# A change to a kernel

A Trainium2 kernel in Tile for eight cores. Each change is traced through the code before it is run; then its result is given, and at the end why.

## The reference

~~~python
import numpy as np
import jax
import jax.numpy as jnp
def _softmax(x, axis=-1):
    return jax.nn.softmax(x, axis=axis)
def _gelu(x):
    return jax.nn.gelu(x, approximate=True)
def _silu(x):
    return jax.nn.silu(x)
def _sigmoid(x):
    return jax.nn.sigmoid(x)
def _layernorm(x, axis=-1, eps=1e-05):
    m = jnp.mean(x, axis=axis, keepdims=True)
    v = jnp.var(x, axis=axis, keepdims=True)
    return (x - m) / jnp.sqrt(v + eps)
def _scatter_add(tgt, idx, src, axis=0):
    return tgt.at[idx].add(src)
def _segment_sum(src, seg, n):
    return jax.ops.segment_sum(src, seg, n)
kernel_name = 'mk_adaln_d1_jaxref_r4_555c22'
def setup_float32(seed: int=0):
    np.random.seed(seed)
    _w = jnp.asarray
    def _L0_attn_setup():
        import jax, jax.numpy as jnp
        import numpy as np
        N_HEADS = 16
        D_HEAD = 128
        D_MODEL = 512
        MAXLEN = 512
        key = jax.random.key(0)
        ks = jax.random.split(key, 9)
        b, t = (2, 512)
        hd = N_HEADS * D_HEAD
        init = 0.02
        return {'x': jax.random.normal(ks[0], (b, t, D_MODEL), dtype=jnp.float32), 'Wq': jax.random.normal(ks[1], (D_MODEL, hd), dtype=jnp.float32) * init, 'bq': jnp.zeros((hd,), dtype=jnp.float32), 'Wk': jax.random.normal(ks[2], (D_MODEL, hd), dtype=jnp.float32) * init, 'bk': jnp.zeros((hd,), dtype=jnp.float32), 'Wv': jax.random.normal(ks[3], (D_MODEL, hd), dtype=jnp.float32) * init, 'bv': jnp.zeros((hd,), dtype=jnp.float32), 'Wo': jax.random.normal(ks[4], (hd, D_MODEL), dtype=jnp.float32) * init, 'bo': jnp.zeros((D_MODEL,), dtype=jnp.float32)}
    _L0_attn_in = _L0_attn_setup()
    def _L0_ffn_setup():
        import jax, jax.numpy as jnp
        import numpy as np
        B, S, H = (2, 256, 512)
        E, K, F = (8, 2, 352)
        N_SHARED = 2
        FS = F * N_SHARED
        ROUTED_SCALE = 1.0
        def _swiglu_mlp(x, wg, wu, wd):
            return jax.nn.silu(x @ wg.T) * (x @ wu.T) @ wd.T
        key = jax.random.key(0)
        ks = jax.random.split(key, 8)
        def w(k, shape, fan_in):
            return jax.random.normal(k, shape, jnp.float32) * (1.0 / np.sqrt(fan_in))
        return {'hidden_states': jax.random.normal(ks[0], (B, S, H), jnp.float32), 'gate_weight': w(ks[1], (E, H), H), 'w_gate': w(ks[2], (E, F, H), H), 'w_up': w(ks[3], (E, F, H), H), 'w_down': w(ks[4], (E, H, F), F), 'sw_gate': w(ks[5], (FS, H), H), 'sw_up': w(ks[6], (FS, H), H), 'sw_down': w(ks[7], (H, FS), FS)}
    _L0_ffn_in = _L0_ffn_setup()
    _L0_c = _w((lambda *s: np.random.randn(*s).astype(np.float32) * 0.05)(4, 512))
    _L0_wmod = _w((lambda *s: np.random.randn(*s).astype(np.float32) * 0.05)(512, 6 * 512) * 512 ** (-0.5))
    _d = {'L0_attn_x': _L0_attn_in['x'], 'L0_attn_Wq': _L0_attn_in['Wq'], 'L0_attn_bq': _L0_attn_in['bq'], 'L0_attn_Wk': _L0_attn_in['Wk'], 'L0_attn_bk': _L0_attn_in['bk'], 'L0_attn_Wv': _L0_attn_in['Wv'], 'L0_attn_bv': _L0_attn_in['bv'], 'L0_attn_Wo': _L0_attn_in['Wo'], 'L0_attn_bo': _L0_attn_in['bo'], 'L0_ffn_gate_weight': _L0_ffn_in['gate_weight'], 'L0_ffn_w_gate': _L0_ffn_in['w_gate'], 'L0_ffn_w_up': _L0_ffn_in['w_up'], 'L0_ffn_w_down': _L0_ffn_in['w_down'], 'L0_ffn_sw_gate': _L0_ffn_in['sw_gate'], 'L0_ffn_sw_up': _L0_ffn_in['sw_up'], 'L0_ffn_sw_down': _L0_ffn_in['sw_down'], 'L0_c': _L0_c, 'L0_wmod': _L0_wmod}
    _x0 = _d['L0_attn_x']
    _d['L0_attn_x'] = jax.random.normal(jax.random.fold_in(jax.random.key(0), 1), (4, 512, 512), dtype=_x0.dtype)
    del _x0
    return _d
def reference_float32(L0_attn_x, L0_attn_Wq, L0_attn_bq, L0_attn_Wk, L0_attn_bk, L0_attn_Wv, L0_attn_bv, L0_attn_Wo, L0_attn_bo, L0_ffn_gate_weight, L0_ffn_w_gate, L0_ffn_w_up, L0_ffn_w_down, L0_ffn_sw_gate, L0_ffn_sw_up, L0_ffn_sw_down, L0_c, L0_wmod):
    def _L0_attn_ref(x, Wq, bq, Wk, bk, Wv, bv, Wo, bo):
        import jax, jax.numpy as jnp
        import numpy as np
        N_HEADS = 16
        D_HEAD = 128
        D_MODEL = 512
        MAXLEN = 512
        b, t, _ = x.shape
        h, dh = (N_HEADS, D_HEAD)
        scale = 1.0 / np.sqrt(dh).astype(np.float32)
        q = (x @ Wq + bq).reshape(b, h, t, dh)
        k = (x @ Wk + bk).reshape(b, t, h, dh).transpose(0, 2, 3, 1)
        v = (x @ Wv + bv).reshape(b, t, h, dh).transpose(0, 2, 1, 3)
        logits = jnp.einsum('bhtd,bhds->bhts', q, k) * scale
        mask = jnp.triu(jnp.full((t, t), -jnp.inf, dtype=x.dtype), k=1)
        weights = jax.nn.softmax(logits + mask, axis=-1)
        out = jnp.einsum('bhts,bhsd->bhtd', weights, v)
        out = out.transpose(0, 2, 1, 3).reshape(b, t, h * dh)
        return out @ Wo + bo
    def _L0_ffn_ref(hidden_states, gate_weight, w_gate, w_up, w_down, sw_gate, sw_up, sw_down):
        import jax, jax.numpy as jnp
        import numpy as np
        B, S, H = (2, 256, 512)
        E, K, F = (8, 2, 352)
        N_SHARED = 2
        FS = F * N_SHARED
        ROUTED_SCALE = 1.0
        def _swiglu_mlp(x, wg, wu, wd):
            return jax.nn.silu(x @ wg.T) * (x @ wu.T) @ wd.T
        b, s, h = hidden_states.shape
        x = hidden_states.reshape(-1, h)
        T = x.shape[0]
        logits = x.astype(jnp.float32) @ gate_weight.astype(jnp.float32).T
        scores = jax.nn.softmax(logits, axis=-1)
        topk_w, topk_idx = jax.lax.top_k(scores, K)
        topk_w = topk_w / (jnp.sum(topk_w, axis=-1, keepdims=True) + 1e-20)
        topk_w = topk_w * ROUTED_SCALE
        cw = jnp.zeros((T, E), jnp.float32).at[jnp.arange(T)[:, None], topk_idx].add(topk_w)
        g = jax.nn.silu(jnp.einsum('th,efh->tef', x, w_gate)) * jnp.einsum('th,efh->tef', x, w_up)
        expert_out = jnp.einsum('tef,ehf->teh', g, w_down)
        y = jnp.einsum('te,teh->th', cw, expert_out).reshape(b, s, h)
        y = y + _swiglu_mlp(x, sw_gate, sw_up, sw_down).reshape(b, s, h)
        return y
    x = L0_attn_x
    mod = (_silu(L0_c) @ L0_wmod).reshape(L0_c.shape[0], 6, 1, -1)
    sa, ca, ga, sb, cb, gb = (mod[:, 0], mod[:, 1], mod[:, 2], mod[:, 3], mod[:, 4], mod[:, 5])
    ga = (2 * (ga >= 0) - 1) * jnp.maximum(jnp.abs(ga), 0.25)
    gb = (2 * (gb >= 0) - 1) * jnp.maximum(jnp.abs(gb), 0.25)
    h = _layernorm(x, axis=-1) * (1 + ca) + sa
    x = x + ga * _L0_attn_ref(h, L0_attn_Wq, L0_attn_bq, L0_attn_Wk, L0_attn_bk, L0_attn_Wv, L0_attn_bv, L0_attn_Wo, L0_attn_bo)
    h = _layernorm(x, axis=-1) * (1 + cb) + sb
    x = x + gb * _L0_ffn_ref(h, L0_ffn_gate_weight, L0_ffn_w_gate, L0_ffn_w_up, L0_ffn_w_down, L0_ffn_sw_gate, L0_ffn_sw_up, L0_ffn_sw_down)
    return x
_drawn_inputs = setup_float32
def setup_float32(seed=0):
    import zlib
    import numpy as np
    out = dict(_drawn_inputs(seed))
    spreads = {'L0_attn_bq': (0.0, 0.8),
     'L0_attn_bk': (0.0, 0.8),
     'L0_attn_bv': (0.0, 0.309),
     'L0_attn_bo': (0.0, 0.29)}
    factors = {'L0_attn_Wq': 8.0, 'L0_attn_Wk': 8.0, 'L0_attn_Wv': 4.167}
    for name, (base, spread) in spreads.items():
        noise = np.random.default_rng([zlib.crc32(name.encode()), seed]).standard_normal(out[name].shape)
        drawn = base * np.exp(spread * noise) if base else spread * noise
        out[name] = jnp.asarray(drawn.astype(out[name].dtype))
    for name, factor in factors.items():
        out[name] = (out[name] * factor).astype(out[name].dtype)
    return out
def setup_inputs():
    return {k: jnp.asarray(v).astype(jnp.bfloat16) for k, v in setup_float32(0).items()}
def reference(**inputs):
    out = reference_float32(**{k: v.astype(jnp.float32) for k, v in inputs.items()})
    return jax.tree.map(lambda v: v.astype(jnp.bfloat16), out)
~~~

## The kernel

This version passes the check below. Parts that the changes do not touch are left out, as marked.

~~~python
from contextlib import ExitStack
import concourse.bass as bass
from concourse import mybir
from concourse.libnrt import PhysicalAddress, get_dma_mask_from_physical, logical_to_physical_core_id
BF = mybir.dt.bfloat16
F32 = mybir.dt.float32
I32 = mybir.dt.int32
ACT = mybir.ActivationFunctionType
ALU = mybir.AluOpType
AX = mybir.AxisListType
PSUM = bass.MemoryType.PSUM
ALL = [list(range(8))]
MESH = ("core_a", "core_b", "hbm")
P = 128
def phys_of(arm, rank):
    lg = arm.logical - arm.logical % 8 + rank
    return logical_to_physical_core_id(lg, arm.node_id_4, trn_type="TRN2")
def route(arm, rank):
    phys = phys_of(arm, rank)
    pa = PhysicalAddress.from_phys(phys, node_id=arm.node_id_4)
    return dict(pid=pa.pnc, routing_id=pa.rid, dma_engine_mask=get_dma_mask_from_physical(arm.pa.phys, phys))
def engines(arm, src, dst):
    return bin(get_dma_mask_from_physical(phys_of(arm, src), phys_of(arm, dst))).count("1")
def input_shard_spec():
    return {
# ... lines 26 to 40 left out
def kernel(tc, ins, outs):
# ... lines 42 to 44 left out
    wq_d, wk_d, wv_d, wo_d = (ins["L0_attn_" + k] for k in ("Wq", "Wk", "Wv", "Wo"))
    bq_d, bk_d, bv_d, bo_d = (ins["L0_attn_" + k] for k in ("bq", "bk", "bv", "bo"))
    gw_d = ins["L0_ffn_gate_weight"]
    wmod_d, c_d = ins["L0_wmod"], ins["L0_c"]
    pid_s = nc.sync.partition_id()
    pid_v = nc.vector.partition_id()
    pid_g = nc.gpsimd.partition_id()
    SC = 1.0 / (128.0 ** 0.5)
    with ExitStack() as top:
        top.enter_context(tc.manual_schedule())
        pool = lambda name, bufs=1, **k: top.enter_context(tc.tile_pool(name=name, bufs=bufs, **k))
        per = pool("per")
        dram = pool("drm", space=bass.MemoryType.DRAM)
        w8 = pool("w8")
# ... lines 59 to 67 left out
        gu = [[per.tile([P, 8, 2, 440], BF, name="gu%d%d" % (a, z)) for z in range(2)] for a in range(2)]
        wd = per.tile([P, 8, 3, 512], BF, name="wd")
        wdr = dram.tile([8, 56, 512], BF, name="wdr")
        grow = dram.tile([1, 512], F32, name="grow")
        cwr = dram.tile([1, 1024], BF, name="cwr")
        recd = dram.tile([4, 512, 512], BF, name="recd")
        wdc = per.tile([112, 4, 512], BF, name="wdc")
        ident = per.tile([P, P], BF, name="ident")
        maskb = per.tile([P, 512], BF, name="maskb")
        gab = per.tile([P, 512], F32, name="gab")
        gbb = per.tile([P, 512], F32, name="gbb")
        modc = per.tile([P, 16], F32, name="modc")
        col, sg = (per.tile([P, 4], F32, name=nm) for nm in ("col", "sg"))
        hl = per.tile([P, 2, 4], BF, name="hl")
        gwT = per.tile([P, 4, 8], BF, name="gwT")
        sc2 = per.tile([P, 4, 2], BF, name="sc2")
        mh = per.tile([P, 1], F32, name="mh")
        kT = per.tile([P, 8, 512], BF, name="kT")
        vv = per.tile([P, 4, 1024], BF, name="vv")
        kTp = per.tile([P, 8, 512], BF, name="kTp")
        vvp = per.tile([P, 4, 1024], BF, name="vvp")
        qT = per.tile([P, 16, 32, 8], BF, name="qT")
        oT = per.tile([P, 16, 256], BF, name="oT")
        xp = per.tile([P, 2, 512], BF, name="xp")
        bor = per.tile([1, 512], BF, name="bor")
        one1 = per.tile([1, P], BF, name="one1")
        cxs = ExitStack()
        late = []
        def flush():
            while late:
                late.pop(0)()
        class Unit:
            def __init__(self, pr, u):
                self.pr, self.u = pr, u
                self.kk, self.vv = (kT, vv) if pr < 4 else (kTp, vvp)
                self.ib = 1 if u else 0
                self.heads = (2 * pr, 2 * pr + 1) if u == 0 else (2 * pr + u - 1,)
                self.nz = len(self.heads)
                self.w = 512 if u else 256
            def logits(self):
                w = self.w
                self.s = s = pA.tile([P, 512], F32, name="s", tag="a")
                for z, h in enumerate(self.heads):
                    nc.tensor.matmul(s[:, z * w:(z + 1) * w], lhsT=qT[:, h, self.ib * 16:(self.ib + 1) * 16, :].rearrange("p a b -> p (a b)"),
                                     rhs=self.kk[:, h % 8, 0:w], start=True, stop=True)
            def rowmax(self):
                self.nm = sp.tile([P, 2], F32, name="nm", tag="nm")
                w = self.w
                for z in range(self.nz):
                    x = self.s[:, z * w:(z + 1) * w]
                    nc.vector.tensor_tensor_reduce(out=x, in0=x, in1=maskb[:, 512 - w:512], scale=-1.0, scalar=3e38, op0=ALU.add, op1=ALU.min,
                                                   accum_out=self.nm[:, z:z + 1])
            def exps(self):
                self.sm = sp.tile([P, 2], F32, name="sm", tag="sm")
                self.p = px_.tile([P, 512], BF, name="p", tag="p")
                w = self.w
                for z in range(self.nz):
                    nc.scalar.activation(self.p[:, z * w:(z + 1) * w], self.s[:, z * w:(z + 1) * w], ACT.Exp, scale=-1.0, bias=self.nm[:, z:z + 1], accum_out=self.sm[:, z:z + 1])
            def recip(self):
                self.rs = sp.tile([P, 2], F32, name="rs", tag="rs")
                nc.vector.reciprocal(self.rs[:, 0:self.nz], self.sm[:, 0:self.nz])
            def diag(self):
                self.dg = dp.tile([P, 2, P], BF, name="dg", tag="dg")
                for z in range(self.nz):
                    nc.vector.tensor_scalar(out=self.dg[:, z, :], in0=ident[:], scalar1=self.rs[:, z:z + 1], scalar2=None, op0=ALU.mult)
            def turn(self):
                self.t = pT.tile([P, 512], F32, name="t", tag="t")
                self.blocks, at = [], 0
                for q in range(4):
                    f = 64 if (q + 1) * P % self.w == 0 else 0
                    nc.tensor.matmul(self.t[:, at:at + P - f], lhsT=self.p[:, q * P:(q + 1) * P], rhs=self.dg[:, q * P // self.w, f:P], start=True, stop=True)
                    self.blocks.append((f, at, at + P - f))
                    at += P - f
            def turned(self, copy):
                self.ts = px_.tile([P, 448], BF, name="ts", tag="ts")
                n = self.blocks[-1][2]
                copy(self.ts[:, 0:n], self.t[:, 0:n])
            def values(self):
                nsb = self.w // P
                if self.u < 2:
                    Unit.o = pO.tile([P, 2, P], F32, name="o", tag="o")
                for z, h in enumerate(self.heads):
                    for sb in range(nsb):
                        f, a0, a1 = self.blocks[z * nsb + sb]
                        nc.tensor.matmul(Unit.o[:, h % 2, f:P], lhsT=self.vv[:, sb, (h % 8) * P:(h % 8 + 1) * P], rhs=self.ts[:, a0:a1],
                                         start=(sb == 0), stop=(sb == nsb - 1))
            def valued(self):
                if self.u != 1:
                    nc.scalar.copy(oT[:, 2 * self.pr:2 * self.pr + 2, self.ib * P:(self.ib + 1) * P], Unit.o[:])
        with ExitStack() as ph1:
            ppool = lambda name, bufs=1, **k: ph1.enter_context(tc.tile_pool(name=name, bufs=bufs, **k))
            b4 = ppool("b4")
            e = ppool("early")
            cT = e.tile([P, 4], BF, name="cT")
            with nc.allow_non_contiguous_dma(reason="small"):
                nc.scalar.dma_start(out=cT[:], in_=c_d[0].rearrange("(n p) -> p n", p=P))
                bkc = e.tile([P, 8], BF, name="bkc")
                bqc = e.tile([P, 8], BF, name="bqc")
            xs = bab.tile([P, 4, 512], BF, name="xs", tag="bA")
# ... lines 167 to 170 left out
            def load_wm(g, tag):
                w = (bab if tag == "bB" else b4).tile([P, 4, 512], BF, name="wm%d" % g, tag=tag)
                nc.sync.dma_start(out=w[:], in_=wmv[:, :, g * 512:(g + 1) * 512])
                return w
            wm0 = load_wm(0, "bB")
            wm1 = load_wm(1, "bC")
            wk = w8.tile([P, 4, 1024], BF, name="wk", tag="wA")
            wv = w8.tile([P, 4, 1024], BF, name="wv", tag="wB")
            wq = w8.tile([P, 4, 1024], BF, name="wq", tag="wC")
# ... lines 180 to 192 left out
            it = e.tile([P, 1], I32, name="it")
            it2 = e.tile([P, 1], I32, name="it2")
            nc.gpsimd.iota(it[:], pattern=[[0, 1]], base=0, channel_multiplier=1)
            si = e.tile([P, 256], BF, name="si")
# ... lines 197 to 199 left out
            heat = pY.tile([P, 512], F32, name="heat", tag="y")
            def warm(n):
                for _ in range(n):
                    nc.tensor.matmul(heat[:], lhsT=zero[:, 0:P], rhs=zero, start=True, stop=True)
            warm(10)
            cf = e.tile([P, 4], F32, name="cf")
            ce = e.tile([P, 4], F32, name="ce")
            stats = e.tile([P, 4, 6], F32, name="stats")
            mv = e.tile([P, 4, 2], F32, name="mv")
            rstd = e.tile([P, 4], F32, name="rstd")
            xn = b4.tile([P, 4, 512], BF, name="xn", tag="bD")
            hT = e.tile([P, 4, 512], BF, name="hT")
            def mod_parts(w, pool, tag):
                ps = pool.tile([P, 4, 2], F32, name="pmc", tag=tag)
                for m in range(4):
                    for k in range(4):
                        nc.tensor.matmul(ps[:, m, :], lhsT=w[:, k, m * P:(m + 1) * P], rhs=sc2[:, k, :], start=(k == 0), stop=(k == 3))
                return ps
            def mod_cols(w, slot, plus1):
                ps = mod_parts(w, pO, "o")
                dst = modc[:, slot * 4:slot * 4 + 4]
                def evac():
                    nc.vector.tensor_reduce(out=dst, in_=ps[:], axis=AX.X, op=ALU.add)
                    if plus1:
                        nc.vector.tensor_scalar(out=dst, in0=dst, scalar1=plus1, scalar2=None, op0=ALU.add)
                return evac
            def mod_rows(w, dst, half, pool, tag, row=None):
                ps = mod_parts(w, pool, tag)
                def signs():
                    nc.vector.tensor_reduce(out=col[:], in_=ps[:], axis=AX.X, op=ALU.add)
                    nc.vector.tensor_scalar(out=sg[:], in0=col[:], scalar1=0.0, scalar2=0.5, op0=ALU.is_ge, op1=ALU.subtract)
                    nc.vector.scalar_tensor_tensor(out=col[:], in0=col[:], scalar=2.0, in1=sg[:], op0=ALU.mult, op1=ALU.mult)
# ... lines 232 to 246 left out
                bc = pool.tile([P, 512], F32, name="bc", tag=tag)
                for m in range(4):
                    for q in range(2):
                        nc.tensor.matmul(bc[:, m * P:(m + 1) * P], lhsT=hl[:, q, m:m + 1].to_broadcast([P, P]), rhs=ident[:], start=(q == 0), stop=(q == 1))
                late.append(lambda: nc.scalar.copy(dst[:], bc[:]))
                yield
            if True:
                nc.scalar.activation(ce[:], cT[:], ACT.Tanh, scale=0.5)
                nc.gpsimd.tensor_scalar(out=ce[:], in0=ce[:], scalar1=0.5, scalar2=0.5, op0=ALU.mult, op1=ALU.add)
                nc.gpsimd.tensor_tensor(out=cf[:], in0=ce[:], in1=cT[:], op=ALU.mult)
                nc.gpsimd.tensor_copy(sc2[:, :, 0], cf[:])
                nc.gpsimd.tensor_tensor(out=sc2[:, :, 1], in0=cf[:], in1=sc2[:, :, 0], op=ALU.subtract)
                for z in range(2):
                    for n in (2 * z, 2 * z + 1):
# ... lines 261 to 263 left out
                    zz = slice(2 * z, 2 * z + 2)
                    nc.vector.tensor_scalar(out=rstd[:, zz], in0=mv[:, zz, 1], scalar1=1e-5, scalar2=None, op0=ALU.add)
                    nc.gpsimd.tensor_tensor(out=rstd[:, zz], in0=rstd[:, zz], in1=mh[:].to_broadcast([P, 2]), op=ALU.pow)
                warm(6)
                ev = [mod_cols(wm0, 0, 0.0)]
                warm(2)
                ev.append(mod_cols(wm1, 1, 1.0))
                for n in range(4):
                    nc.vector.tensor_scalar(out=xn[:, n, :], in0=xs[:, n, :], scalar1=mv[:, n, 0:1], scalar2=rstd[:, n:n + 1],
                                            op0=ALU.subtract, op1=ALU.mult)
                    if n > 1:
                        ev[n - 2]()
                for hc in range(4):
                    tp = (pT if hc < 2 else pA).tile([P, 512], BF, name="tp", tag="t" if hc < 2 else "a")
                    for n in range(4):
                        nc.tensor.transpose(tp[:, n * P:(n + 1) * P], xn[:, n, hc * P:(hc + 1) * P], ident[:])
                    if hc % 2 == 0:
                        nc.vector.tensor_scalar(out=hT[:, hc, :], in0=tp[:], scalar1=modc[:, 4 + hc:5 + hc], scalar2=modc[:, hc:hc + 1],
                                                op0=ALU.mult, op1=ALU.add)
                    else:
                        nc.scalar.activation(hT[:, hc, :], tp[:], ACT.Identity, bias=modc[:, hc:hc + 1], scale=modc[:, 4 + hc:5 + hc])
                nc.vector.tensor_scalar(out=it2[:], in0=it[:], scalar1=3, scalar2=3, op0=ALU.arith_shift_right, op1=ALU.logical_shift_left)
                tf = e.tile([P, 2], F32, name="tf")
                nc.vector.tensor_tensor(out=it2[:], in0=it2[:], in1=it[:], op=ALU.add)
                nc.vector.tensor_copy(tf[:, 0:1], it2[:])
                nc.vector.tensor_scalar(out=tf[:, 1:2], in0=tf[:, 0:1], scalar1=8.0, scalar2=None, op0=ALU.add)
                tj = e.tile([P, 1], F32, name="tj")
                nc.vector.tensor_copy(tj[:], tf[:, bass.ds(pid_v % 2, 1)])
                nc.vector.tensor_scalar(out=maskb[:, 256:512], in0=si[:], scalar1=tj[:], scalar2=-1e30, op0=ALU.is_gt, op1=ALU.mult)
                with nc.allow_non_contiguous_dma(reason="small"):
                    nc.gpsimd.dma_start(out=bqc[:], in_=bq_d.rearrange("(n p) -> p n", p=P))
                bvb = e.tile([P, 1024], BF, name="bvb")
                nc.gpsimd.dma_start(out=bvb[:], in_=bv_d.rearrange("(o f) -> o f", o=1).to_broadcast([P, 1024]))
                bkf = e.tile([P, 8], F32, name="bkf")
                bqf = e.tile([P, 8], F32, name="bqf")
                bqs = e.tile([P, 8], F32, name="bqs")
                nc.vector.tensor_copy(bkf[:], bkc[:])
                nc.vector.tensor_copy(bqf[:], bqc[:])
                nc.vector.tensor_scalar(out=bqs[:], in0=bqc[:], scalar1=SC, scalar2=None, op0=ALU.mult)
            hTr = e.tile([P, 2, 4, 256], BF, name="hTr")
            jg = pid_g % 2
            nc.gpsimd.tensor_copy(hTr[:, 0], hT[:, :, bass.ds(jg * 256, 256)])
            nc.gpsimd.tensor_copy(hTr[:, 1], hT[:, :, bass.ds(256 - jg * 256, 256)])
            raws = []
            for a in range(2):
                wr, ws = ins["L0_ffn_" + ("w_gate", "w_up")[a]], ins["L0_ffn_" + ("sw_gate", "sw_up")[a]]
                raw = bab.tile([P, 4, 512], BF, name="raw%d" % a, tag="b" + "AB"[a])
                raws.append(raw)
                nc.sync.dma_start(out=raw[:, 0:2, :], in_=wr[0, 0:256].rearrange("(n p) h -> p n h", p=P))
                nc.sync.dma_start(out=raw[0:96, 2, :], in_=wr[0, 256:352])
                nc.sync.dma_start(out=raw[96:128, 2, :], in_=ws[0:32])
                nc.sync.dma_start(out=raw[0:56, 3, :], in_=ws[32:88])
            rawd = b4.tile([P, 4, 512], BF, name="rawd", tag="bC")
            nc.sync.dma_start(out=rawd[:, :, 0:352], in_=ins["L0_ffn_w_down"][0].rearrange("(n p) f -> p n f", p=P))
            nc.sync.dma_start(out=rawd[:, :, 352:440], in_=ins["L0_ffn_sw_down"].rearrange("(n p) f -> p n f", p=P))
            gwr = e.tile([8, 512], BF, name="gwr")
            nc.gpsimd.dma_start(out=gwr[:], in_=gw_d[:, :])
            nc.gpsimd.dma_start(out=bor[:], in_=bo_d.rearrange("(o f) -> o f", o=1))
            xr = x_d[0].rearrange("(i r z) d -> i r z d", i=2, r=16)
            for ib in range(2):
                nc.sync.dma_start(out=xp[:, ib, :], in_=xr[ib][:, bass.ds((pid_s % 2) * 8, 8), :])
            cx = cxs.enter_context(tc.collective(
                replica_groups=ALL, sems=9,
                shared_outs=[kTp[:], vvp[:], wd[:], wdr[:]] + [gu[a][z][:] for a in range(2) for z in range(2)]))
            def swap(i, dst, src):
                for arm in tc.SwitchCoreId([mybir.EngineType.Pool]):
                    to = route(arm, (arm.logical % 8) ^ 1)
                    cx.remote_dma(dst[:].rearrange("p a b -> p (a b)"), src[:].rearrange("p a b -> p (a b)"), remote_sem=cx.sems[i], **to)
            for h in range(8):
                ps = pA.tile([P, 512], F32, name="pk", tag="a")
                for k in (0, 1, 2, 3):
                    nc.tensor.matmul(ps[:], lhsT=wk[:, k, h * P:(h + 1) * P], rhs=hT[:, k, :], start=(k == 0), stop=(k == 3))
                nc.scalar.activation(kT[:, h, :], ps[:], ACT.Identity, bias=bkf[:, h:h + 1])
            wov = wo_d.rearrange("(z n p) f -> z p n f", p=P, z=2)
            wo0 = w8.tile([P, 8, 512], BF, name="wo0", tag="wA")
            nc.sync.dma_start(out=wo0[:], in_=wov[bass.ds(pid_s % 2, 1)].squeeze(0))
            swap(0, kTp, kT)
            waits = []
            def gather_gu(hz, mg, si_):
                for a in range(2):
                    pool, tag = ((pT, "t"), (pT, "t"), (pY, "y"), (pO, "o"))[2 * hz + a]
                    tp = pool.tile([P, 2, 512], BF, name="tp2", tag=tag)
                    for z in range(2):
                        for n in range(4):
                            w = 128 if n < 3 else 56
                            nc.tensor.transpose(tp[:, z, n * P:n * P + w], raws[a][0:w, n, (2 * hz + z) * P:(2 * hz + z + 1) * P], ident[0:w, 0:w])
                    def send(a=a, tp=tp):
                        if a:
                            nc.vector.tensor_copy(mg[:, 2 * a:2 * a + 2], tp[:, :, 0:440])
                        else:
                            nc.scalar.copy(mg[:, 2 * a:2 * a + 2], tp[:, :, 0:440])
                        inc = cx.remote_dma_broadcast_einops(gu[a][hz][:].rearrange("p r k f -> p r (k f)"), mg[:, 2 * a:2 * a + 2].rearrange("p k f -> p (k f)"),
                                                             remote_sem=cx.sems[si_ + a], repeat="R p f -> S p R f")
                        waits.append((cx.sems[si_ + a], inc, gu[a][hz][:]))
                    late.append(send)
                    yield
            def values(n, cc, pool, tag):
                ps = pool.tile([P, 512], F32, name="pv", tag=tag)
                for k in range(4):
                    nc.tensor.matmul(ps[:], lhsT=hT[:, k, n * P:(n + 1) * P], rhs=wv[:, k, cc * 512:(cc + 1) * 512], start=(k == 0), stop=(k == 3))
                late.append(lambda: nc.vector.tensor_tensor(out=vv[:, n, cc * 512:(cc + 1) * 512], in0=ps[:], in1=bvb[:, cc * 512:(cc + 1) * 512], op=ALU.add))
            def queries(half):
                for c2 in range(4):
                    ps = (pA, pY, pO)[half + half * (c2 % 2)].tile([P, 2, 8, 32], F32, name="pq", tag="ayo"[half + half * (c2 % 2)])
                    for z in range(2):
                        cb = 2 * c2 + z
                        for k in range(4):
                            nc.tensor.matmul(ps[:, z].rearrange("p a b -> p (a b)"), lhsT=wq[:, k, cb * P:(cb + 1) * P], rhs=hTr[:, half, k, :],
                                             start=(k == 0), stop=(k == 3))
                    def evac(c2=c2, ps=ps):
                        dst = qT[:, half * 8:half * 8 + 8]
                        for z in range(2):
                            cb = 2 * c2 + z
                            if c2 % 2:
                                nc.vector.tensor_scalar(out=dst[:, :, :, cb], in0=ps[:, z], scalar1=bqf[:, cb:cb + 1], scalar2=SC, op0=ALU.add, op1=ALU.mult)
                            else:
                                nc.scalar.activation(dst[:, :, :, cb], ps[:, z], ACT.Identity, bias=bqs[:, cb:cb + 1], scale=SC)
# ... lines 381 to 384 left out
            mgu0 = b4.tile([P, 4, 440], BF, name="mgu0", tag="bD")
            for _ in gather_gu(0, mgu0, 2):
                flush()
            values(0, 0, pO, "o")
            wo = [wo0[:, h, :] for h in range(8)]
            def landed(i, dst):
                for arm in tc.SwitchCoreId([mybir.EngineType.Pool]):
                    cx.wait_inc(cx.sems[i], bin(route(arm, (arm.logical % 8) ^ 1)["dma_engine_mask"]).count("1"), acquire=[dst[:]])
            def rest():
# ... lines 394 to 396 left out
                landed(0, kTp)
                for i, (n, cc) in enumerate(((2, 0), (3, 0), (2, 1), (3, 1))):
                    values(n, cc, *((pO, "o") if i % 2 else (pY, "y")))
                    yield
                swap(1, vvp, vv)
                wm2 = load_wm(2, "bD")
                mdw = w8.tile([P, 8, 512], BF, name="mdw", tag="wB")
                md = mdw[:, 0:4]
                nc.sync.dma_start(out=mdw[:, 4:8, :], in_=wmv[:, :, 4 * 512:5 * 512])
                wm4 = mdw[:, 4:8]
                for _ in queries(1):
                    yield
                rest.w35 = w35 = w8.tile([P, 8, 512], BF, name="w35", tag="wC")
                nc.sync.dma_start(out=w35[:, 0:4, :], in_=wmv[:, :, 3 * 512:4 * 512])
                wm3 = w35[:, 0:4]
                landed(1, vvp)
                mgu1 = xpool.tile([P, 4, 440], BF, name="mgu1", tag="x2")
                yield from gather_gu(1, mgu1, 4)
                wov1 = wov[bass.ds((pid_s + 1) % 2, 1)].squeeze(0)
                for z in range(2):
                    w = bab.tile([P, 4, 512], BF, name="wo1%d" % z, tag="b" + "AB"[z])
                    nc.sync.dma_start(out=w[:], in_=wov1[:, 4 * z:4 * z + 4, :])
                    wo.extend(w[:, h, :] for h in range(4))
                for n in range(4):
                    w = 128 if n < 3 else 56
                    tp = (pO if n % 2 else pY).tile([P, 512], BF, name="tp3", tag="yo"[n % 2])
                    for z in range(4):
                        nc.tensor.transpose(tp[0:w, z * P:(z + 1) * P], rawd[:, z, n * P:n * P + w], ident[:])
                    late.append(lambda n=n, w=w, tp=tp: nc.vector.tensor_copy(md[0:w, n, :], tp[0:w, :]))
                    if n % 2:
                        yield
# ... lines 428 to 431 left out
                tp = pT.tile([P, 4, 8], BF, name="tpg", tag="t")
                for k in range(4):
                    nc.tensor.transpose(tp[:, k, :], gwr[:, k * P:(k + 1) * P], ident[0:8, 0:8])
                late.append(lambda: nc.vector.tensor_copy(gwT[:], tp[:]))
                yield from mod_rows(wm2, gab, 1.0, pO, "o")
                late.append(mod_cols(wm4, 3, 1.0))
                yield
# ... lines 439 to 442 left out
            NU = len(units)
            def step(k):
                at = lambda i: units[i] if 0 <= i < NU else None
                if at(k + 4):
                    at(k + 4).logits()
                if at(k + 1):
                    at(k + 1).recip()
                if at(k + 2):
                    at(k + 2).exps()
                if at(k + 3):
                    at(k + 3).rowmax()
                if at(k + 1):
                    at(k + 1).diag()
                flush()
                if at(k - 2):
                    at(k - 2).values()
                if at(k):
                    at(k).turn()
                if at(k - 2):
                    at(k - 2).valued()
                if at(k):
                    at(k).turned(nc.scalar.copy if k < 10 or k > 18 or k % 3 else nc.vector.tensor_copy)
            fill = rest()
            HALF = 18
            def project(acc, ib, heads):
                for h in heads:
                    nc.tensor.matmul(acc[:], lhsT=oT[:, h, ib * P:(ib + 1) * P], rhs=wo[h], start=(h == 0), stop=False)
                if 15 in heads:
                    nc.tensor.matmul(acc[:], lhsT=one1[:], rhs=bor[:], start=False, stop=True)
            acc0 = None
            for k in range(-4, HALF + 1):
                if k < 0:
                    next(fill, None)
                step(k)
                if k >= 0:
                    next(fill, None)
                if k >= 11:
                    if acc0 is None:
                        acc0 = pY.tile([P, 512], F32, name="acc0", tag="y")
                    project(acc0, 0, (2 * k - 22, 2 * k - 21))
            for _ in fill:
                flush()
            flush()
        wm5 = rest.w35[:, 4:8]
        nc.sync.dma_start(out=wm5, in_=wmv[:, :, 5 * 512:6 * 512])
        with ExitStack() as ph3:
            ppool = lambda name, bufs=1, **k: ph3.enter_context(tc.tile_pool(name=name, bufs=bufs, reuse_waits="tile", **k))
            F = ppool("ffn")
            g1 = ppool("g1", bufs=3)
            gl = ppool("gl", bufs=29)
            x2 = xpool.tile([P, 2, 512], F32, name="x2", tag="x2")
            guc = F.tile([P, 4, 2, 4, 2, 56], BF, name="guc")
            stats = F.tile([P, 2, 6], F32, name="st2")
            mv = F.tile([P, 2, 2], F32, name="mv2")
            rstd = F.tile([P, 2], F32, name="rstd2")
            xn = F.tile([P, 2, 512], BF, name="xn2")
            h2 = F.tile([P, 4, 256], BF, name="h2")
            cwb = F.tile([P, 2, 8, P], BF, name="cwb")
            def head(ib):
                acc = acc0
                if ib:
                    acc = head.acc
                    yield
                    project(acc, 1, (14, 15))
                    yield
                nc.vector.tensor_tensor(out=x2[:, ib, :], in0=acc[:], in1=gab[:], op=ALU.mult)
                nc.gpsimd.tensor_tensor(out=x2[:, ib, :], in0=x2[:, ib, :], in1=xp[:, ib, :], op=ALU.add)
                yield
                if ib:
                    yield
                nc.vector.bn_stats(out=stats[:, ib, :], in_=x2[:, ib, :])
                if ib:
                    yield
                nc.vector.bn_aggr(out=mv[:, ib, :], in_=stats[:, ib, :])
                nc.vector.tensor_scalar(out=rstd[:, ib:ib + 1], in0=mv[:, ib, 1:2], scalar1=1e-5, scalar2=None, op0=ALU.add)
                nc.gpsimd.tensor_tensor(out=rstd[:, ib:ib + 1], in0=rstd[:, ib:ib + 1], in1=mh[:], op=ALU.pow)
                yield
                nc.vector.tensor_scalar(out=xn[:, ib, :], in0=x2[:, ib, :], scalar1=mv[:, ib, 0:1], scalar2=rstd[:, ib:ib + 1],
                                        op0=ALU.subtract, op1=ALU.mult)
                yield
                if ib:
                    yield
                    yield
                for q in range(2):
                    tp = (pT if ib else pA).tile([P, 2, P], BF, name="tph", tag="t" if ib else "a")
                    for z in range(2):
                        nc.tensor.transpose(tp[:, z, :], xn[:, ib, (2 * q + z) * P:(2 * q + z + 1) * P], ident[:])
                    for z in range(2):
                        hc = 2 * q + z
                        dst = h2[:, hc, ib * P:(ib + 1) * P]
                        if q:
                            nc.vector.tensor_scalar(out=dst, in0=tp[:, z, :], scalar1=modc[:, 12 + hc:13 + hc], scalar2=modc[:, 8 + hc:9 + hc],
                                                    op0=ALU.mult, op1=ALU.add)
                        else:
                            nc.scalar.activation(dst, tp[:, z, :], ACT.Identity, bias=modc[:, 8 + hc:9 + hc], scale=modc[:, 12 + hc:13 + hc])
# ... lines 538 to 540 left out
                lg = pT.tile([P, 8], F32, name="lg", tag="t")
                for k in range(4):
                    nc.tensor.matmul(lg[:], lhsT=h2[:, k, ib * P:(ib + 1) * P], rhs=gwT[:, k, :], start=(k == 0), stop=(k == 3))
                T = lambda nm, w, dt=F32: F.tile([P, w], dt, name="%s%d" % (nm, ib))
                pr_, nmx, zs, top8, sel, cw = T("prb", 8), T("nmx", 1), T("zs", 1), T("top8", 8), T("sel", 8), T("cw", 8, BF)
                nc.vector.tensor_reduce(out=nmx[:], in_=lg[:], axis=AX.X, op=ALU.max, negate=True)
                nc.scalar.activation(pr_[:], lg[:], ACT.Exp, bias=nmx[:], accum_out=zs[:])
                yield
                nc.vector.reciprocal(zs[:], zs[:])
                nc.vector.tensor_scalar(out=pr_[:], in0=pr_[:], scalar1=zs[:], scalar2=None, op0=ALU.mult)
                if ib:
                    yield
                nc.vector.max(out=top8[:], in_=pr_[:])
                nc.vector.scalar_tensor_tensor(out=sel[:], in0=pr_[:], scalar=top8[:, 1:2], in1=pr_[:], op0=ALU.is_ge, op1=ALU.mult)
                nc.vector.tensor_scalar(out=zs[:], in0=top8[:, 0:1], scalar1=top8[:, 1:2], scalar2=1e-20, op0=ALU.add, op1=ALU.add)
                if ib:
                    yield
                nc.vector.reciprocal(zs[:], zs[:])
                nc.vector.tensor_scalar(out=cw[:], in0=sel[:], scalar1=zs[:], scalar2=None, op0=ALU.mult)
                yield
                yield
                if ib:
                    with nc.allow_non_contiguous_dma(reason="small"):
                        nc.sync.dma_start(out=cwr[0].rearrange("(e p) -> p e", p=P), in_=cw[:])
                    nc.sync.dma_start(out=cwb[:, 1].rearrange("p e t -> p (e t)"), in_=cwr[:].to_broadcast([P, 1024]))
                    return
                for q in range(2):
                    cps = pT.tile([P, 4, P], F32, name="cps", tag="t")
                    for z in range(4):
                        nc.tensor.matmul(cps[:, z, :], lhsT=cw[:, 4 * q + z:4 * q + z + 1].to_broadcast([P, P]), rhs=ident[:], start=True, stop=True)
                    nc.scalar.copy(cwb[:, ib, 4 * q:4 * q + 4, :], cps[:])
                yield
            chunks = [(a, 3) for a in range(4)] + [(r, k) for r in range(8) for k in range(3)]
            NC_ = len(chunks)
            def hidden(ib, idx):
                r, k = chunks[idx]
                M = 128 if k < 3 else 112
                hidden.n += 1
                wide = hidden.wide and hidden.n % 2
                ps = ((pT if ib else pO) if wide else pA).tile([P, 2, P], F32, name="gup", tag=("t" if ib else "o") if wide else "a")
                for a in range(2):
                    for hc in range(4):
                        if k < 3:
                            w = gu[a][hc // 2][:, r, hc % 2, k * P:(k + 1) * P]
                        else:
                            w = guc[:, r, a, hc].rearrange("p a b -> p (a b)")
                        nc.tensor.matmul(ps[0:M, a, :], lhsT=w, rhs=h2[:, hc, ib * P:(ib + 1) * P], start=(hc == 0), stop=(hc == 3))
                s = g1.tile([P, P], F32, name="sil", tag="sil")
                nc.scalar.activation(s[0:M, :], ps[0:M, 0, :], ACT.Tanh, scale=0.5)
                nc.vector.scalar_tensor_tensor(out=s[0:M, :], in0=s[0:M, :], scalar=1.0, in1=ps[0:M, 0, :], op0=ALU.add, op1=ALU.mult)
                g = gl.tile([P, P], BF, name="gg", tag="gg")
                def product():
                    nc.vector.tensor_tensor(out=g[0:M, :], in0=ps[0:M, 1, :], in1=s[0:M, :], op=ALU.mult)
                    if k < 3:
                        n = 128 if k < 2 else 96
                        nc.gpsimd.tensor_tensor(out=g[0:n, :], in0=g[0:n, :], in1=cwb[0:n, ib, r, :], op=ALU.mult)
                if hidden.last:
                    hidden.last()
                hidden.last = product
                return g
            hidden.last, hidden.n, hidden.wide = None, 0, True
            def down(y, idx, g, c0, c1):
                r, k = chunks[idx]
                M = 128 if k < 3 else 112
                nc.tensor.matmul(y[:, 0:c1 - c0], lhsT=g[0:M, :], rhs=wd[:, r, k, c0:c1] if k < 3 else wdc[:, r, c0:c1],
                                 start=(idx == 0), stop=(idx == NC_ - 1))
            pend = []
            y0 = pY.tile([P, 512], F32, name="y0", tag="y")
            def chunk0(lag):
                if chunk0.next < NC_:
                    pend.append((chunk0.next, hidden(0, chunk0.next)))
                    chunk0.next += 1
                while len(pend) > lag:
                    idx, g = pend.pop(0)
                    down(y0, idx, g, 0, 512)
# ... lines 616 to 618 left out
            LAG = 6
            late.append(lambda: next(h0))
            for sem, inc, dst in waits[0:4]:
                cx.wait_inc(sem, inc, acquire=[dst])
            def gucs():
                for a in range(2):
                    for z in range(2):
                        for par in range(2):
                            nc.gpsimd.tensor_copy(guc[:, :, a, 2 * z:2 * z + 2, par, :],
                                                  gu[a][z][:].rearrange("p (r b) k f -> p r b k f", b=2)[:, :, par, :, 384:440])
                            if par:
                                yield
            gc = gucs()
            for _ in range(3):
                next(gc)
            for k in range(HALF + 1, NU + 2):
                step(k)
                late.append(lambda: next(h0, 0))
                if k > 19:
                    next(gc, 0)
                if k == 19:
                    head.acc = pA.tile([P, 512], F32, name="acc1", tag="a")
                project(head.acc, 1, ((0, 1, 2), (3, 4, 5), (6, 7, 8), (9,), (10, 11), (12, 13), ())[k - 19])
                if k >= 22:
                    chunk0(8)
            flush()
            for sem, inc, dst in waits[4:]:
                cx.wait_inc(sem, inc, acquire=[dst])
            for q in range(2):
                nc.sync.dma_start(out=wdc[q * 56:(q + 1) * 56, :, :], in_=wdr[:].rearrange("(a b) p f -> b p a f", b=2)[q])
            for z, src in enumerate((kT, vv)):
                nc.sync.dma_start(out=recd[2 * z:2 * z + 2].rearrange("b t f -> (b t f)").rearrange("(p f) -> p f", p=P),
                                  in_=src[:].rearrange("p a f -> p (a f)"))
            cxs.close()
            hidden.wide = True
            while next(h0, 0) is None or next(h1, 0) is None:
                chunk0(LAG)
            gbm = mod_rows(wm5, gbb, 0.5, pT, "t", grow)
            while chunk0.next < NC_:
                flush()
                next(gbm, 0)
                chunk0(LAG)
            ov = out.rearrange("b (i t) h -> i b t h", i=2)
            rv = recd[:].rearrange("b (i t) h -> i b t h", i=2)
            recv = recd[:].rearrange("b (i r j c) h -> b i r j c h", i=2, r=16, j=2)
            ob = w8.tile([P, 2, 512], BF, name="ob", tag="wC")
            with tc.collective(replica_groups=ALL, shared_outs=[recd[:]], sems=3) as cc:
                def send(i, ib, c0, c1, y):
                    w = c1 - c0
                    nc.vector.tensor_tensor(out=gab[:, c0:c1], in0=y[:, 0:w], in1=gbb[:, c0:c1], op=ALU.mult)
                    done = (nc.vector if ib else nc.gpsimd).tensor_tensor(out=ob[:, ib, c0:c1], in0=gab[:, c0:c1], in1=x2[:, ib, c0:c1], op=ALU.add)
                    for arm in tc.SwitchCoreId([mybir.EngineType.Pool]):
                        me = arm.logical % 8
                        cc.remote_dma(recv[me // 2, ib, :, me % 2, :, c0:c1], ob[:, ib, c0:c1], remote_sem=cc.sems[i], **route(arm, 0))
                        if me == 0:
                            cc.wait_inc(cc.sems[i], sum(engines(arm, r, 0) for r in range(8)), acquire=[rv[ib][:, :, c0:c1]])
                    return done
                def store(ib, c0, c1, after=None):
                    with tc.If(pid_s == 0):
                        st = nc.sync.dma_start(out=ov[ib][:, :, c0:c1], in_=rv[ib][:, :, c0:c1])
                        if after is not None:
                            tc.add_manual_dep(st.ins, after.ins.name, mybir.DependencyInfo(mybir.DependencyClass.Sync, mybir.DependencyReason.DATA))
                ya = pO.tile([P, 256], F32, name="ya", tag="o")
                yb = pO.tile([P, 256], F32, name="yb", tag="o")
# ... lines 683 to 711 left out
~~~

## The check

Each version is built for the chip and then run in the instruction-level simulator with its race detector on. The run must end, and the outputs must be finite and agree with the reference within bounds. A version can fail by a data race, a semaphore race, a deadlock, NaN or inf, wrong values, a read of memory that it has not written, or a refusal by the build. The simulator fills memory that was never written with NaN and refuses most reads of bytes that still belong to an earlier tile. Tile gives a tile its slot at its first write; tiles of one tag take their slots in the order in which the code first writes them, while other ready work may be reordered; a deadlock over slots is found when the kernel is built.

## Change 1, to the kernel above

~~~diff
--- before.py
+++ after.py
@@ -89,7 +89,6 @@
         qT = per.tile([P, 16, 32, 8], BF, name="qT")
         oT = per.tile([P, 16, 256], BF, name="oT")
         xp = per.tile([P, 2, 512], BF, name="xp")
-        bor = per.tile([1, 512], BF, name="bor")
         one1 = per.tile([1, P], BF, name="one1")
         cxs = ExitStack()
         late = []
@@ -318,7 +317,6 @@
             nc.sync.dma_start(out=rawd[:, :, 352:440], in_=ins["L0_ffn_sw_down"].rearrange("(n p) f -> p n f", p=P))
             gwr = e.tile([8, 512], BF, name="gwr")
             nc.gpsimd.dma_start(out=gwr[:], in_=gw_d[:, :])
-            nc.gpsimd.dma_start(out=bor[:], in_=bo_d.rearrange("(o f) -> o f", o=1))
             xr = x_d[0].rearrange("(i r z) d -> i r z d", i=2, r=16)
             for ib in range(2):
                 nc.sync.dma_start(out=xp[:, ib, :], in_=xr[ib][:, bass.ds((pid_s % 2) * 8, 8), :])
@@ -412,6 +410,7 @@
                 landed(1, vvp)
                 mgu1 = xpool.tile([P, 4, 440], BF, name="mgu1", tag="x2")
                 yield from gather_gu(1, mgu1, 4)
+                nc.sync.dma_start(out=kT[:, 6, :], in_=bo_d.rearrange("(o f) -> o f", o=1).to_broadcast([P, 512]))
                 wov1 = wov[bass.ds((pid_s + 1) % 2, 1)].squeeze(0)
                 for z in range(2):
                     w = bab.tile([P, 4, 512], BF, name="wo1%d" % z, tag="b" + "AB"[z])
@@ -466,9 +465,7 @@
             HALF = 18
             def project(acc, ib, heads):
                 for h in heads:
-                    nc.tensor.matmul(acc[:], lhsT=oT[:, h, ib * P:(ib + 1) * P], rhs=wo[h], start=(h == 0), stop=False)
-                if 15 in heads:
-                    nc.tensor.matmul(acc[:], lhsT=one1[:], rhs=bor[:], start=False, stop=True)
+                    nc.tensor.matmul(acc[:], lhsT=oT[:, h, ib * P:(ib + 1) * P], rhs=wo[h], start=(h == 0), stop=(h == 15))
             acc0 = None
             for k in range(-4, HALF + 1):
                 if k < 0:
@@ -505,8 +502,11 @@
                     yield
                     project(acc, 1, (14, 15))
                     yield
-                nc.vector.tensor_tensor(out=x2[:, ib, :], in0=acc[:], in1=gab[:], op=ALU.mult)
-                nc.gpsimd.tensor_tensor(out=x2[:, ib, :], in0=x2[:, ib, :], in1=xp[:, ib, :], op=ALU.add)
+                tmp = kT[:, 2 * ib:2 * ib + 2, :].rearrange("p a b -> p (a b)").bitcast(F32)
+                nc.vector.tensor_tensor(out=tmp, in0=acc[:], in1=gab[:], op=ALU.mult)
+                if ib:
+                    yield
+                nc.gpsimd.tensor_tensor(out=x2[:, ib, :], in0=x2[:, ib, :], in1=tmp, op=ALU.add)
                 yield
                 if ib:
                     yield
@@ -631,11 +631,17 @@
             gc = gucs()
             for _ in range(3):
                 next(gc)
+            def residual(ib):
+                nc.gpsimd.tensor_tensor(out=x2[:, ib, :], in0=kT[:, 6, :], in1=gab[:], op=ALU.mult)
+                nc.gpsimd.tensor_tensor(out=x2[:, ib, :], in0=x2[:, ib, :], in1=xp[:, ib, :], op=ALU.add)
+            residual(0)
             for k in range(HALF + 1, NU + 2):
                 step(k)
                 late.append(lambda: next(h0, 0))
                 if k > 19:
                     next(gc, 0)
+                if k == 24:
+                    residual(1)
                 if k == 19:
                     head.acc = pA.tile([P, 512], F32, name="acc1", tag="a")
                 project(head.acc, 1, ((0, 1, 2), (3, 4, 5), (6, 7, 8), (9,), (10, 11), (12, 13), ())[k - 19])
~~~

### Trace

1. The diff, in order.
 - `bor` ([1,512] BF) goes, and so does its gpsimd load.
 - In `rest`, after `gather_gu(1, mgu1, 4)`, a sync DMA broadcasts `bo_d` over 128 partitions into `kT[:, 6, :]` (512 BF, 1024 bytes per partition).
 - `project` loses the K=1 bias matmul; `stop` becomes `(h == 15)`.
 - `head` writes `tmp`, a float32 view of `kT[:, 2*ib:2*ib+2, :]`, on VectorE, then adds it into `x2[:, ib]` on GpSimd. For ib=1 one `yield` is added.
 - `residual(ib)` puts `bo*gab + xp` in `x2[:, ib]` on GpSimd: ib=0 before the last step loop, ib=1 at k=24.

2. Arithmetic. Before: `(attn + bo)*gab + xp`. After: `bo*gab + xp`, then `+ attn*gab`. Tokens are on partitions and features on the free axis, so a row broadcast of `bo` is the right shape for `gab` [P,512]. The sums are equal up to rounding.

3. PSUM groups. `acc0` takes heads (2k-22, 2k-21) for k=11..18: 0,1 first, 14,15 last. `acc1` takes 0-2, 3-5, 6-8, 9, 10-11, 12-13, then 14,15 in `head(1)`. Each starts at h=0 and ends at h=15, so both groups close before the VectorE read. `one1` merely loses its reader.

4. Operand legality. `kT[:, 0:2, :]` is 1024 contiguous BF per partition, 2048 bytes, viewed as 512 float32; ib=1 starts 2048 bytes on, a multiple of 4. The VectorE multiply has one PSUM input (`acc`) and one SBUF input. The GpSimd ops touch only `kT`, `gab`, `xp`, `x2` and `tmp`, all SBUF, which satisfies the Trainium skill's PSUM page (GpSimd cannot access PSUM). Mixed BF and F32 inputs on GpSimd already occur in the old `x2 + xp`.

5. Is `kT[:, 6]` still wanted as keys when the DMA is written? NU is 24, since the project tuple has 7 entries for `k in range(19, NU+2)`. Units of `pr < 4` use `kT`, 12 of them. `rest` makes `queries(1)`, heads 8-15, only midway, and ib=0 of head 0 must be valued by k=11, so pairs 0-3 fit units 0-11; the `units` list itself is left out. Head 6 lies in units 3 and 10, with logits at steps -1 and 6.

6. Counting `next(fill)`: k=-4..-1 give calls 1-4, k=0 gives call 5, after `step(0)`. Before the DMA come the four printed `values` yields, those of `queries(1)` (its tail is left out), and two from `gather_gu`. Lines 394-396 are left out too; the value blocks not printed elsewhere are (1,0), (0,1), (1,1). With four query yields and none in the hidden lines, the DMA falls in call 11, after `step(6)`, which has already written `logits(10)`. With three more it is call 14, k=9. Either way the head 6 reads precede the DMA in program order, and Tile then makes a WAR edge. The margin is smallest if the hidden lines hold no yields.

7. Another reader of `kT[:, 6]` is `swap(0, kTp, kT)`. `landed(0, kTp)` shows the peer's data arriving, not the own send finishing. What orders the overwrite is Tile's access history on `kT`. The printed code already overwrites a remote-DMA source from the sync queue: `wm2 = load_wm(2, "bD")` reuses the bytes of `mgu0`, which `remote_dma_broadcast_einops` reads. The same tracking covers `kT`.

8. Scratch rows `kT[:, 0:4]`. `tmp` of ib=0 is first written when `late` runs `next(h0)` in the flush of `step(19)`. That step's logits call is for unit 23; heads 0-3 were read long before. `tmp` of ib=1 comes only after the loop, when `h1` is driven.

9. `x2` shares tag "x2" with `mgu1`, and its first write moves from VectorE to GpSimd in `residual(0)`. Could Pool hang there? Both `mgu1` sends were flushed while `rest` was still being driven, before `residual(0)`. Pool already sits behind `waits[0:4]`, the four gu arrivals. No send still owed stands between, so the slot is released by transfers already running.

10. Writers before readers. `gab` is filled by the `late` copy in `mod_rows(wm2, gab, ...)` within `rest`, flushed before phase 3. `xp` is loaded early. `residual(0)` is written before the first `next(h0)`. `residual(1)` at k=24 precedes `h1`, since the closing `while` advances `h1` only after `h0` ends; the lines creating both are left out. `gab` is overwritten only in `send`, later. GpSimd's consecutive in-place ops get Tile's semaphores, which the skill's GPSIMD page demands only across cores' partitions; here each core keeps its own 16.

11. The extra yield costs one `chunk0` in the `while` loop. There are 28 chunks: four go at k=22..25, and `h1` now shows 15 yields plus any in hidden lines 538-540. About 19 to 24 are used, leaving at least four trips for `gbm`. The middle of `mod_rows` is left out, so its yield count cannot be formed; one trip fewer is a mild risk.

12. `recd` is filled from `kT` and `vv` after the loop. Rows 0-1 of `kT` now hold float32 bytes, so some 16-bit halves read as BF will be NaN patterns. Does this reach an output? On core 0 all eight cores' sends overwrite `recv[me // 2, ib, :, me % 2, :, c0:c1]`, and `wait_inc` with `acquire=[rv[ib]...]` precedes the store; other cores never store. The DMA is a same-dtype byte copy, no arithmetic. Whether the simulator tests copied bytes for NaN is not printed, so this stays the main doubt. `tmp` of ib=1 written afterwards waits by WAR for that copy.

13. Weighing. No certain fault was found. Possible, in order: an early overwrite of head 6 keys (F) if hidden yields are fewer, NaN patterns in the `recd` fill (E), `gbm` running short. The riskiest new access is the DMA into `kT[:, 6, :]`; it is closed by `at(k + 4).logits()` reading head 6 at step 6 at the latest under the inferred order. The forecast is a pass.

Verdict before the run: it passes the check (chance of passing: 64 in 100).

### Result

The version produced NaN or inf.

~~~text
concourse.bass_interp.WorkerFailure: Worker process crashed during simulation: 3 (exit code 1)
Worker 3 raised bass_rust.NonfiniteError: kT_158 has 235 nan elements, 0.04482269287109375%
~~~

## Trying a fix

Step 12 found this. The 235 nan elements are 0.0448% of 524288, all 128 x 8 x 512 of `kT`, as the `recd` fill reads them in BF on worker 3. The scratch needs F32 storage without BF readers; `gbb` stays unused until `gbm`.

~~~diff
--- before.py
+++ after.py
@@ -503,5 +503,5 @@
                     project(acc, 1, (14, 15))
                     yield
-                tmp = kT[:, 2 * ib:2 * ib + 2, :].rearrange("p a b -> p (a b)").bitcast(F32)
+                tmp = gbb[:]
                 nc.vector.tensor_tensor(out=tmp, in0=acc[:], in1=gab[:], op=ALU.mult)
                 if ib:
~~~

`kT` now holds only BF keys and the `bo` row, so the `recd` fill copies finite values. `gbb` is already [P, 512] F32, so no space is added. Both blocks share it: the ib=1 multiply waits for the ib=0 add, and `gbm` is created only after `h1` ends. Left-out lines of `mod_rows` could still need more trips than remain, and a later race could have been hidden. Both risks look small, so a pass is likely. Chance of passing: 87 in 100.

The patched version passed the check.

The run confirms that F32 scratch outside `kT` clears the error; the patched version was not run on a chip. The patch removes the NaN patterns that the check rejects and keeps the change whole; it changes no value that reaches the output. It gives up separate scratch per block: the ib=1 multiply now waits for the ib=0 add. "Step 12 found this" is too strong, since that step left it as a doubt. That `gbb` "stays unused until `gbm`" rests partly on left-out lines.

## Why change 1 failed

To pass this check, bytes written through a float32 bitcast must also be finite under any floating-point dtype in which a later DMA copy reads them. The simulator rejects NaN patterns even in a DMA that only copies. Before the change this fill was safe, because `kT` held only finite bfloat16 keys.

On a chip nothing would be harmed by these values, because the fill is a same-dtype byte copy that is overwritten on core 0 before it is stored and never stored on the other cores; only the checker objects.

The trace in hindsight. Step 12 reached the cause and then let it go. It asked whether the NaN patterns reach an output, and left open whether the simulator tests copied bytes. The check lists "NaN or inf" among the faults without limiting it to the outputs, so reaching an output was not required.

No count was made. The low half of a float32 is close to random bits, and about 1/256 × 127/128 of such halves are NaN when read as bfloat16. One `tmp` has 128 × 512 = 65536 low halves, so about 254 are expected, and a tile without a NaN pattern is practically impossible.

Step 13 then ranked it below a possible early overwrite of the head 6 keys. That order was wrong, and so was "No certain fault was found": the NaN patterns were near certain, while the early overwrite was only possible.

Step 9 was also wrong to say that Pool sits behind `waits[0:4]`. A `cx.wait_inc` by default only announces a count and holds no engine; a later access to the buffer in `acquire` waits for it. Pool is held before `residual(0)` by the copies of the first three `next(gc)`, which read three of the four `gu` buffers.

The early overwrite and the shortage of `gbm` trips, from steps 6 and 11, rest on lines that the patch leaves alone, and the patched version passed. Step 8's order, with `tmp` of ib=1 written only after the loop, fits the message's count of about one tile.

To carry over. When a tile is reused as scratch of another dtype through a bitcast, list every later read of those bytes under the tile's own dtype, dummy fills included. If such a read remains before the bytes are rewritten, estimate how many elements would be NaN patterns under that dtype.
